# A change to a kernel

A Trainium2 kernel in raw Bass. Each change is traced through the code before it is run; then its result is given, and at the end why.

## The inputs

From the reference program:

~~~python
kernel_name = 'mk_seq_preln_d1_jaxref_r4_edf942'
_drawn_inputs = setup_inputs
def setup_inputs(seed: int=0):
    np.random.seed(seed)
    _w = jnp.asarray
    def _L0_attn_setup():
        import jax, jax.numpy as jnp
        import numpy as np
        import math
        B, S, D = (8, 512, 256)
        def _trunc_normal(key, shape, fan_in, fan_out):
            std = math.sqrt(2.0 / (fan_in + fan_out))
            return jax.random.truncated_normal(key, -3.0, 3.0, shape, jnp.float32) * std
        key = jax.random.key(seed)
        kx, kq, kk, kv, ko = jax.random.split(key, 5)
        return {'in_features': jax.random.normal(kx, (B, S, D), jnp.float32), 'Wq': _trunc_normal(kq, (D, D), D, D), 'Wk': _trunc_normal(kk, (D, D), D, D), 'Wv': _trunc_normal(kv, (D, D), D, D), 'Wo': _trunc_normal(ko, (D, D), D, D)}
    _L0_attn_in = _L0_attn_setup()
    def _L0_ffn_setup():
        import jax, jax.numpy as jnp
        import numpy as np
        E = 8
        D = 256
        H = 512
        TOP_K = 2
        key = jax.random.key(seed)
        k_x, k_g, k_w1, k_w2 = jax.random.split(key, 4)
        B, S = (4, 512)
        inp = {'input': jax.random.normal(k_x, (B, S, D), dtype=jnp.float32), 'Wg': jax.random.normal(k_g, (D, E), dtype=jnp.float32) * 0.02, 'W1': jax.random.normal(k_w1, (E, D, H), dtype=jnp.float32) * 0.02, 'b1': jnp.zeros((E, H), dtype=jnp.float32), 'W2': jax.random.normal(k_w2, (E, H, D), dtype=jnp.float32) * 0.02, 'b2': jnp.zeros((E, D), dtype=jnp.float32)}
        return inp
    _L0_ffn_in = _L0_ffn_setup()
    _d = {'L0_attn_in_features': _L0_attn_in['in_features'], 'L0_attn_Wq': _L0_attn_in['Wq'], 'L0_attn_Wk': _L0_attn_in['Wk'], 'L0_attn_Wv': _L0_attn_in['Wv'], 'L0_attn_Wo': _L0_attn_in['Wo'], 'L0_ffn_Wg': _L0_ffn_in['Wg'], 'L0_ffn_W1': _L0_ffn_in['W1'], 'L0_ffn_b1': _L0_ffn_in['b1'], 'L0_ffn_W2': _L0_ffn_in['W2'], 'L0_ffn_b2': _L0_ffn_in['b2']}
    _x0 = _d['L0_attn_in_features']
    _d['L0_attn_in_features'] = jax.random.normal(jax.random.fold_in(jax.random.key(seed), 1), (1, 4096, 256), dtype=_x0.dtype)
    del _x0
    return _d
def setup_inputs(seed=0):
    import zlib
    import numpy as np
    out = dict(_drawn_inputs(seed))
    spreads = {'L0_ffn_b1': (0.0, 0.365), 'L0_ffn_b2': (0.0, 0.1)}
    factors = {}
    for name, (base, spread) in spreads.items():
        noise = np.random.default_rng([zlib.crc32(name.encode()), seed]).standard_normal(out[name].shape)
        drawn = base * np.exp(spread * noise) if base else spread * noise
        out[name] = jnp.asarray(drawn.astype(out[name].dtype))
    for name, factor in factors.items():
        out[name] = (out[name] * factor).astype(out[name].dtype)
    return out
~~~

## The kernel

This version passes the check below. Parts that the changes do not touch are left out, as marked.

~~~python
from contextlib import ExitStack
import numpy as np
import concourse.bass as bass
from concourse import mybir
F32, F32R, I32, U32 = (mybir.dt.float32, mybir.dt.float32r, mybir.dt.int32, mybir.dt.uint32)
ALU, ACT, AX = mybir.AluOpType, mybir.ActivationFunctionType, mybir.AxisListType
P = 128
S, D, E, H = 4096, 256, 8, 512
DC, HC = D // P, H // P
QB = 512
NB = S // QB
TB = QB // P
NT = S // P
NP2 = NT // 2
SCALE = 1.0 / float(np.sqrt(D))
EPS = 1e-5
LOW = -3.0e38
REGION = S + P
ZERO_TILE = E * REGION
ROW = D + 4
C_TOK, C_E1, C_GD, C_G2 = D, D + 1, D + 2, D + 3
FT = 2 * S // P + E
# ... lines 23 to 28 stand in the diff
def moe_block(nc, x, wq, wk, wv, wo, wg, w1, b1, w2, b2, out):
    xg = nc.dram_tensor("xg_rows", (ZERO_TILE + P, ROW), F32, kind="Internal").ap()
    x_tiles = x[0].rearrange("(n p) d -> p n d", p=P)
    out_tiles = out.rearrange("(n p) d -> p n d", p=P)
    es = ExitStack()
    with es:
        def sb(name, shape, dt=F32, stack=es):
            return stack.enter_context(nc.sbuf_tensor(name, shape, dt))
        def sem(name):
            return es.enter_context(nc.semaphore(name))
        ident = sb("ident", [P, P])
        ones = sb("ones", [P, P])
        upper = sb("upper", [P, P])
        causal = sb("causal", [P, P])
        half_neg = sb("half_neg", [P, 2])
        iota_e = sb("iota_e", [P, E])
        lane = sb("lane", [P, 1])
        tok_ids = sb("tok_ids", [P, NT], I32)
        wg_sb = sb("wg_sb", [P, DC, E])
        cum = sb("cum", [P, E])
        pad_row = sb("pad_row", [P, ROW])
        tile_e = sb("tile_e", [P, FT])
        tab_rows = sb("tab_rows", [P, FT], I32)
# ... lines 52 to 62 left out
        v_hi, v_lo = (A(n, [P, NT, D], F32R) for n in ("v_hi", "v_lo"))
# ... lines 64 to 68 left out
        pt_hi, pt_lo = (A(n, [P, TB, P], F32R) for n in ("pt_hi", "pt_lo"))
# ... lines 70 to 100 left out
        B = lambda name, shape, dt=F32: sb(name, shape, dt, ff)
        w1_hi, w1_lo = (B(n, [P, E, DC, H], F32R) for n in ("w1_hi", "w1_lo"))
        w2_hi, w2_lo = (B(n, [P, E, HC, D], F32R) for n in ("w2_hi", "w2_lo"))
# ... lines 104 to 138 left out
        x2_ready, x2t_ps, x2t_sb, logits_ps = map(sem, ("x2_ready", "x2t_ps", "x2t_sb", "logits_ps"))
        top_chain, top_ready, hot_chain, hot_ready = map(sem, ("top_chain", "top_ready", "hot_chain", "hot_ready"))
        ex_ready, rank_ps, cum_ready, slot_chain, slots_ready = map(
            sem, ("ex_ready", "rank_ps", "cum_ready", "slot_chain", "slots_ready"))
# ... lines 143 to 146 left out
        w1_loaded = [sem(f"w1_loaded{e}") for e in range(E)]
        w2_loaded = [sem(f"w2_loaded{e}") for e in range(E)]
        fb_loaded, w1_hi_done, w2_hi_done, w1_done, w2_done = map(
            sem, ("fb_loaded", "w1_hi_done", "w2_hi_done", "w1_done", "w2_done"))
# ... lines 151 to 157 left out
        def over_blocks(eng, body):
            body(0)
            with eng.Fori(1, NB - 1) as qb:
                body(qb)
            body(NB - 1)
        def over_chunks(eng, qb, body):
            if isinstance(qb, int) and qb == 0:
                return
            with eng.Fori(0, qb) as kc:
                body(kc)
        def has_next(qb):
            return not (isinstance(qb, int) and qb == NB - 1)
        def tile(qb, j):
            return qb * TB + j
        def routed(qb, j, back):
            if isinstance(qb, int):
                t = tile(qb, j) - back
                return (t if t >= 0 else None), t % TB
            return tile(qb, j) - back, (j - back) % TB
        def apart(eng):
            eng.nop(nofuse=True)
        def word_registers(eng):
            return [eng.alloc_register(f"{w}_word_{eng.engine.name}") for w in ("last", "next")]
# ... lines 181 to 194 left out
        def _(sp):
            for n, w in enumerate((wq, wk, wv, wo)):
# ... lines 197 to 215 left out
            def load_ffn_first():
                sp.wait_ge(scores_saved, chunk0(NB, 0))
                for e in range(E):
                    sp.dma_start(w1_lo[:, e].bitcast(F32), w1[e].rearrange("(c p) n -> p c n", p=P)
                                 ).then_inc(w1_loaded[e], 16)
# ... lines 221 to 226 left out
            def body(qb):
                nxt = has_next(qb)
                if nxt:
                    load_pair(qb + 1, 0)
                    load_pair(qb + 1, 1)
                for j in range(TB):
                    t1, j1 = routed(qb, j, 1)
                    if nxt and j in (1, 2):
                        store_xt(qb + 1, j - 1)
                    if not nxt and j == TB - 1:
                        load_ffn_first()
                    if t1 is not None:
                        store_x1(t1, j1)
                    if nxt or j < TB - 1:
                        load_residual(tile(qb, j) + 1, (j + 1) % TB)
            over_blocks(sp, body)
            for i, e in enumerate(W2_ORDER):
                sp.wait_ge(pv_done, chunk0(NB - 1, TB - 1) + i + 1)
                sp.dma_start(w2_lo[:, e].bitcast(F32), w2[e].rearrange("(c p) n -> p c n", p=P)
                             ).then_inc(w2_loaded[e], 16)
            store_x1(NT - 1, TB - 1)
# ... lines 248 to 253 left out
            for k in range(4):
                sp.wait_ge(scattered[k], 32 * (NT // 4))
            for k in range(2):
                sp.wait_ge(added[k], 16)
                sp.wait_ge(x1_stored[k], 16 * (NT // 2))
# ... lines 259 to 267 left out
            with sp.Fori(1, FT // FU) as r:
# ... lines 269 to 273 left out
        def _(pe):
# ... lines 275 to 313 left out
            def values(nb, k):
# ... lines 315 to 318 left out
                elif not (isinstance(nb, int) and nb == 0):
# ... lines 320 to 336 left out
            def queries_rest(nb):
# ... lines 338 to 341 left out
                for m, bank in enumerate((ps_x, ps_v)):
# ... lines 343 to 354 left out
            def transpose_probs(n, blocks):
                pe.wait_ge(probs_ready, n + 1)
                for b in range(blocks):
# ... lines 358 to 361 left out
                    elif b == 1:
# ... lines 363 to 366 left out
                        pe.wait_ge(pt_done, 2 * n + (1 if blocks > 2 else 2))
                    if b == 2:
                        pe.wait_ge(pt_done, 2 * n + 2)
                    ins = three(ps_o[:, j % 2], [((pt_hi[:, b], pt_lo[:, b]),
                                                  (v_hi[:, v0 + b] if isinstance(v0, int) else
                                                   v_hi[:, bass.ds(v0 + b, 1), :].rearrange("p a d -> p (a d)"),
                                                   v_lo[:, v0 + b] if isinstance(v0, int) else
                                                   v_lo[:, bass.ds(v0 + b, 1), :].rearrange("p a d -> p (a d)")))],
                                start=first and b == 0, stop=b == blocks - 1, check=False)
                ins.then_inc(pv_done, 1)
            def transpose_x2(t, j):
                pe.wait_ge(x2_ready, t + 1)
                for c in range(DC):
                    ins = nc.tensor.transpose(ps_r[:, c * P:(c + 1) * P], rows[:, j, c * P:(c + 1) * P], ident[:])
                ins.then_inc(x2t_ps, 1)
            def logits(t):
                pe.wait_ge(x2t_sb, t + 1)
                for c in range(DC):
                    ins = nc.tensor.matmul(ps_r[:, D:D + E], x2t[:, c], wg_sb[:, c], start=(c == 0), stop=(c == DC - 1))
                ins.then_inc(logits_ps, 1)
            def rank(t):
                pe.wait_ge(hot_ready, t + 1)
# ... lines 389 to 400 stand in the diff
                if t5 is not None:
# ... lines 402 to 410 stand in the diff
            values(0, 0)
            transpose_pair(0, 1)
            values(0, 1)
            queries_first(0)
            queries_rest(0)
            pe.wait_ge(q_done, 1)
            scores(0, 0, 0, P)
            def body(qb):
                nxt = has_next(qb)
                for j in range(TB):
                    t, n0, n1 = tile(qb, j), chunk0(qb, j), chunk0(qb, j) + qb + 1
                    if nxt and j == 2:
                        values(qb + 1, 0)
                        transpose_pair(qb + 1, 1)
                    if nxt and j == 3:
                        values(qb + 1, 1)
                    routing(qb, j)
                    if nxt and j == 1:
                        transpose_pair(qb + 1, 0)
                    transpose_probs(n0, j + 1)
                    if j < TB - 1:
                        pe.wait_ge(q_done, 2 * qb + 2)
                        scores(n1, j + 1, qb * QB, (j + 2) * P)
                    elif nxt:
                        pe.wait_ge(q_done, 2 * (qb + 1) + 1)
                        scores(n1, 0, (qb + 1) * QB, P)
                        scores(n1 + 1, 0, qb * QB, QB)
                    pe.wait_ge(v_done, 2 * (qb + 1))
                    if not (isinstance(t, int) and t < 2):
                        pe.wait_ge(x1_done, t - 1)
                    weigh_values(n0, j, j + 1, qb * TB, True)
                    def chunk(kc):
                        transpose_probs(n0 + 1 + kc, TB)
                        if j < TB - 1:
                            scores(n1 + 1 + kc, j + 1, kc * QB, QB)
# ... lines 446 to 459 stand in the diff
            def transpose_rows(t, u, early):
                pe.wait_ge(xf_loaded[u], 16 * (t // FU + 1) if isinstance(t, int) else 16 * early)
                if not (isinstance(t, int) and t < 2):
                    pe.wait_ge(fx_done, t - 1)
                for c in range(DC):
                    ins = nc.tensor.transpose(ps[:, 2 + u % 2, c * P:(c + 1) * P], xf[:, u, c * P:(c + 1) * P], ident[:])
                ins.then_inc(fx_ps, 1)
            def up(t, u, e):
                pe.wait_ge(fx_done, t + 1)
                if not (isinstance(t, int) and t < 2):
                    pe.wait_ge(h_done, t - 1)
                w = lambda m, c: m[:, bass.ds(e, 1), c, :].rearrange("p a n -> p (a n)")
                three(ps[:, u % 2, :], [((fx_hi[:, u % 2, c], fx_lo[:, u % 2, c]), (w(w1_hi, c), w(w1_lo, c)))
                                        for c in range(DC)]).then_inc(h_ps, 1)
            def down(t, u, e):
                pe.wait_ge(ht_done, t + 1)
                if not (isinstance(t, int) and t < 2):
                    pe.wait_ge(y_biased, t - 1)
                w = lambda m, c: m[:, bass.ds(e, 1), c, :].rearrange("p a n -> p (a n)")
                three(ps[:, 6 + u % 2, 0:D], [((ht_hi[:, u % 2, c], ht_lo[:, u % 2, c]), (w(w2_hi, c), w(w2_lo, c)))
                                              for c in range(HC)]).then_inc(y_ps, 1)
            def transpose_h(t, u):
# ... lines 482 to 488 left out
            pe.wait_ge(w1_done, E)
            def turn(t, u, r):
# ... lines 491 to 493 left out
                if not (isinstance(t, int) and t < 2):
                    if isinstance(t, int) and t == 2:
                        pe.wait_ge(w2_done, E)
# ... lines 497 to 505 left out
            with pe.Fori(1, FT // FU - 1) as r:
# ... lines 507 to 517 left out
        def _(act):
# ... lines 519 to 525 left out
            def xs_high(nb, k):
# ... lines 527 to 531 left out
                elif not (isinstance(nb, int) and nb == 0):
# ... lines 533 to 562 left out
            def routing(qb, j):
                t2, _ = routed(qb, j, 2)
                if t2 is not None and (not isinstance(t2, int) or t2 < NT):
                    act.wait_ge(x2t_ps, t2 + 1)
                    if not (isinstance(t2, int) and t2 == 0):
                        act.wait_ge(logits_ps, t2)
                    copy(x2t[:].rearrange("p c n -> p (c n)"), ps_r[:, 0:D]).then_inc(x2t_sb, 1)
            def gate_exp(qb, j):
                t3, j3 = routed(qb, j, 3)
                if t3 is not None and (not isinstance(t3, int) or t3 < NT):
                    act.wait_ge(top_ready, t3 + 1)
                    k = j3 % 2
                    if not (isinstance(t3, int) and t3 < 2):
                        act.wait_ge(row_ready, t3 - 1)
                    nc.scalar.activation(ex[:, k:k + 1], top[:, k, 0:1], ACT.Exp, bias=top[:, k, 1:2],
                                         scale=-1.0).then_inc(ex_ready, 1)
# ... lines 579 to 591 left out
            def weights_high(hi, raw_at, loaded, done, e):
                act.wait_ge(loaded[e], 16)
                copy(hi[:, e].rearrange("p c n -> p (c n)"), raw_at[:, e].bitcast(F32).rearrange("p c n -> p (c n)")
                     ).then_inc(done, 1)
            def body(qb):
                nxt = has_next(qb)
                for j in range(TB):
                    n0 = chunk0(qb, j)
                    pt_high(n0, j + 1)
                    routing(qb, j)
                    if nxt and j == 1:
                        xs_high(qb + 1, 0)
                    if nxt and j == 2:
                        v_high(qb + 1, 0)
                        xs_high(qb + 1, 1)
                    if nxt and j == 3:
                        v_high(qb + 1, 1)
                    def chunk(kc):
                        exps(n0 + 1 + kc, j, s_sb[:, j % 2, bass.ds(kc * QB, QB)], QB, bass.ds(kc, 1))
                        pt_high(n0 + 1 + kc, TB)
                    if nxt or j < TB - 1:
                        over_chunks(act, qb, chunk)
                    else:
# ... lines 615 to 621 stand in the diff
                        diagonal_exps(qb + 1, 0)
                    if nxt and j == 2:
# ... lines 624 to 639 stand in the diff
            def fx_high(t, u):
                act.wait_ge(fx_ps, t + 1)
                if not (isinstance(t, int) and t < 2):
                    act.wait_ge(h_ps, t - 1)
                copy(fx_hi[:, u % 2].rearrange("p c n -> p (c n)"), ps[:, 2 + u % 2, 0:D]).then_inc(fx_hi_done, 1)
            def ht_high(t, u):
                act.wait_ge(ht_ps, t + 1)
                if not (isinstance(t, int) and t < 2):
                    act.wait_ge(y_ps, t - 1)
                nc.scalar.activation(ht_hi[:, u % 2].rearrange("p c n -> p (c n)"), ps[:, 4 + u % 2, :], ACT.Relu
                                     ).then_inc(ht_hi_done, 1)
            def y_gated(t, u, half):
                act.wait_ge(y_biased, t + 1)
                act.wait_ge(gate_ready, t + 1)
                if not (isinstance(t, int) and t < 2):
                    act.wait_ge(added[u % 2], 16 * (half + 1))
                nc.scalar.activation(y_sb[:, u % 2], y_b[:, u % 2], ACT.Copy, scale=gate[:, u:u + 1]).then_inc(y_done, 1)
            fx_high(0, 0)
            def turn(t, u, r):
                if not (isinstance(t, int) and t == FT - 1):
                    fx_high(t + 1, (u + 1) % FU)
                ht_high(t, u)
# ... lines 662 to 665 left out
            with act.Fori(1, FT // FU - 1) as r:
# ... lines 667 to 673 left out
        def _(dve):
# ... lines 675 to 718 left out
            def save_diagonal(n, qb, j):
                dve.wait_ge(scores_ps, n + 1)
                if not (isinstance(n, int) and n <= 1):
                    dve.wait_ge(probs_ready, chunk0(qb, j - 1) if j else chunk0(qb - 1, TB - 1))
                m = run_max[:, j % 2:j % 2 + 1]
                if j:
                    V.tensor_scalar(s_diag[:, j % 2, 0:j * P], ps_s[:, 0:j * P], 1.0, LOW, ALU.mult,
                                    ALU.max, accum_out=m).then_inc(diag_part, 1)
                    dve.wait_ge(diag_part, qb * (TB - 1) + j)
# ... lines 728 to 768 left out
            def x2_normalise(t, j, turn4):
                k = j % 2
                dve.wait_ge(rstd2_ready, t + 1)
                if not (isinstance(t, int) and t < 4):
                    dve.wait_ge(scattered[j], 32 * turn4)
                V.tensor_scalar(rows[:, j, 0:D], x1[:, k], mv2[:, k, 0:1], rstd2[:, k, 1:2], ALU.subtract, ALU.mult
                                ).then_inc(x2_ready, 1)
            def choose(t, j):
                k = j % 2
                dve.wait_ge(logits_ps, t + 1)
                if not (isinstance(t, int) and t < 2):
                    dve.wait_ge(hot_ready, t - 1)
                apart(dve)
                V.max(top[:, k], ps_r[:, D:D + E]).then_inc(top_chain, 1)
                dve.wait_ge(top_chain, t + 1)
                apart(dve)
                V.max_index(top_i[:, k], top[:, k], ps_r[:, D:D + E]).then_inc(top_ready, 1)
            def slots(t, j):
                k = j % 2
                dve.wait_ge(rank_ps, t + 1)
                dve.wait_ge(ex_ready, t + 1)
                if not (isinstance(t, int) and t < 2):
                    dve.wait_ge(row_ready, t - 1)
                for c in range(2):
                    V.tensor_tensor_reduce(junk[:, c], ps_r[:, D + 16:D + 16 + E], hot[:, k, c], 1.0, 0.0, ALU.mult,
                                           ALU.add, slot_f[:, k, c:c + 1])
                V.tensor_scalar(den[:, 0:1], ex[:, k:k + 1], 1.0, None, ALU.add).then_inc(slot_chain, 1)
                dve.wait_ge(slot_chain, t + 1)
                V.reciprocal(den[:, 1 + k:2 + k], den[:, 0:1]).then_inc(slots_ready, 1)
            def routing(qb, j):
                t2, _ = routed(qb, j, 2)
# ... lines 800 to 806 stand in the diff
                if t4 is not None:
                    slots(t4, j4)
            def t1_half(qb, j):
                return 2 * qb + (j - 1) // 2 + 1
            x_statistics(0, 0)
            x_normalise(0, 0)
            dve.wait_ge(wstage_hi, 2)
            low(wb_lo[:].rearrange("p c n -> p (c n)"), ps_x[:], wb_hi[:].rearrange("p c n -> p (c n)")
                ).then_inc(wstage_sb, 1)
            x_statistics(0, 1)
            xs_low(0, 0)
            x_normalise(0, 1)
            v_low(0, 0)
            xs_low(0, 1)
            v_low(0, 1)
            q_low_first(0)
            q_low_rest(0)
            dve.wait_ge(consts_ready, 1)
            save_diagonal(0, 0, 0)
            negate_max(0, 0, 1)
            def weights_low(lo, hi, hi_done, done, i, e):
                dve.wait_ge(hi_done, i + 1)
                flat = lambda m: m[:, e].rearrange("p c n -> p (c n)")
                V.tensor_tensor(flat(lo), flat(lo).bitcast(F32), flat(hi).bitcast(F32), ALU.subtract).then_inc(done, 1)
            def body(qb):
                nxt = has_next(qb)
                for j in range(TB):
                    t, n0, n1 = tile(qb, j), chunk0(qb, j), chunk0(qb, j) + qb + 1
                    t1, j1 = routed(qb, j, 1)
                    pt_low(n0, j + 1)
                    if j < TB - 1:
                        save_diagonal(n1, qb, j + 1)
                    elif nxt:
                        save_diagonal(n1, qb + 1, 0)
                        save_scores(n1 + 1, 0, qb * QB)
                    if nxt and j == 0:
                        x_statistics(qb + 1, 0)
                    if nxt and j == 1:
                        xs_low(qb + 1, 0)
                    if nxt and j == 2:
                        v_low(qb + 1, 0)
                        xs_low(qb + 1, 1)
                    if nxt and j == 3:
                        v_low(qb + 1, 1)
                    def chunk(kc):
                        pt_low(n0 + 1 + kc, TB)
                        if j < TB - 1:
                            save_scores(n1 + 1 + kc, j + 1, kc * QB)
                        elif nxt:
                            save_scores(n1 + 2 + kc, 0, kc * QB)
                    if not (isinstance(qb, int) and qb == 0):
                        chunk(0)
                    routing(qb, j)
                    if not (isinstance(qb, int) and qb < 2):
                        chunk(1)
                    if t1 is not None:
                        attention_out(t1, j1, n0, t1_half(qb, j))
                    if nxt and j == 1:
                        x_normalise(qb + 1, 1)
# ... lines 866 to 872 stand in the diff
                    if j < TB - 1:
# ... lines 874 to 880 stand in the diff
                        x_statistics(qb + 1, 1)
                    if nxt and j == 2:
                        q_low_first(qb + 1)
                    if nxt and j == 3:
                        q_low_rest(qb + 1)
            body(0)
            body(1)
            body(2)
            with dve.Fori(3, NB - 1) as qb:
# ... lines 890 to 904 stand in the diff
                ins.then_inc(tab_chain, 1)
                dve.wait_ge(tab_chain, link_n[0])
            dve.wait_ge(counts_ps, 1)
            V.tensor_copy(pad_slot[:], ps_s[:, 0:E]).then_inc(pads_ready, 1)
            link(V.scalar_tensor_tensor(cnt[:, 0], iota_e[:], -float(REGION), ps_s[:, 0:E], ALU.mult, ALU.add))
            link(V.tensor_scalar(cnt[:, 1], cnt[:, 0], 1.0 / P, (P - 1.0) / P - 127.5 / 256, ALU.mult, ALU.add))
            link(V.tensor_copy(cnt_i[:], cnt[:, 1]))
            link(V.tensor_copy(cnt[:, 2], cnt_i[:]))
            link(V.tensor_tensor_scan(cnt[:, 3], ones[:, 0:E], cnt[:, 2], 0.0, ALU.mult, ALU.add))
            over_t = lambda ap: ap[:, None, :].to_broadcast([P, FT, E])
            link(V.tensor_tensor(past[:], iota_t[:, :, None].to_broadcast([P, FT, E]), over_t(cnt[:, 3]), ALU.is_ge))
            V.tensor_reduce(tmpf[:, 0, :], past[:], AX.X, ALU.add)
            link(V.tensor_scalar(cnt[:, 1], cnt[:, 2], -float(P), float(REGION), ALU.mult, ALU.add))
            V.tensor_tensor(past_tiles[:], past[:], over_t(cnt[:, 2]), ALU.mult)
            link(V.tensor_tensor(past[:], past[:], over_t(cnt[:, 1]), ALU.mult))
            link(V.tensor_reduce(tmpf[:, 1, :], past[:], AX.X, ALU.add))
            link(V.scalar_tensor_tensor(tmpf[:, 1, :], iota_t[:], float(P), tmpf[:, 1, :], ALU.mult, ALU.add))
            V.tensor_scalar(tile_e[:], tmpf[:, 0, :], E - 1.0, None, ALU.min)
            link(V.tensor_scalar(tmpf[:, 1, :], tmpf[:, 1, :], float(ZERO_TILE), None, ALU.min))
            V.tensor_copy(tab_rows[:], tmpf[:, 1, :]).then_inc(tab_ready, 1)
            link(V.tensor_tensor(digit[:], digit[:], tile_e[:].rearrange("p (r u) -> p r u", u=FU), ALU.mult))
            link(V.tensor_reduce(cnt_w[:], digit[:], AX.X, ALU.add))
            V.tensor_copy(tab_words[:], cnt_w[:]).then_inc(tab_ready, 1)
            V.tensor_reduce(tmpf[:, 1, :], past_tiles[:], AX.X, ALU.add)
            link(V.tensor_scalar(tmpf[:, 0, :], tmpf[:, 0, :], float(E), float(FT), ALU.is_ge, ALU.mult))
            link(V.tensor_tensor(tmpf[:, 1, :], tmpf[:, 0, :], tmpf[:, 1, :], ALU.add))
            link(V.tensor_tensor(tmpf[:, 1, :], tmpf[:, 1, :], iota_t[:], ALU.min))
            V.tensor_copy(fence[:], tmpf[:, 1, :]).then_inc(tab_ready, 1)
            def add_b1(t, u, e):
                dve.wait_ge(h_ps, t + 1)
                if not (isinstance(t, int) and t < 2):
                    dve.wait_ge(ht_ps, t - 1)
                V.tensor_tensor(h_sb[:, u % 2], ps[:, u % 2, :],
                                b1_sb[:, bass.ds(e, 1), :].rearrange("p a n -> p (a n)"), ALU.add).then_inc(h_done, 1)
            def fx_low(t, u):
                dve.wait_ge(fx_hi_done, t + 1)
                low(fx_lo[:, u % 2].rearrange("p c n -> p (c n)"), ps[:, 2 + u % 2, 0:D],
                    fx_hi[:, u % 2].rearrange("p c n -> p (c n)")).then_inc(fx_done, 1)
            def ht_low(t, u):
                dve.wait_ge(ht_hi_done, t + 1)
                V.scalar_tensor_tensor(ht_lo[:, u % 2].rearrange("p c n -> p (c n)"), ps[:, 4 + u % 2, :], 0.0,
                                       ht_hi[:, u % 2].rearrange("p c n -> p (c n)").bitcast(F32), ALU.max,
                                       ALU.subtract).then_inc(ht_done, 1)
            def add_b2(t, u, e):
                dve.wait_ge(y_ps, t + 1)
                if not (isinstance(t, int) and t < 2):
# ... lines 951 to 957 stand in the diff
            dve.wait_ge(fb_loaded, 32)
            def turn(t, u):
                add_b1(t, u, expert(words, u))
                if not (isinstance(t, int) and t == FT - 1):
                    fx_low(t + 1, (u + 1) % FU)
                if not (isinstance(t, int) and t < 2):
                    add_b2(t - 2, (u - 2) % FU, expert(words, u - 2))
                ht_low(t, u)
            regs = word_registers(dve)
            load_word(dve, regs, 0)
            dve.reg_mov(regs[0], regs[1])
            words = next_words(dve, regs)
            load_word(dve, regs, 1)
            for u in range(FU):
                turn(u, u)
            with dve.Fori(1, FT // FU - 1) as r:
                words = next_words(dve, regs)
                for u in range(FU):
                    turn(r * FU + u, u)
                    if u == FU // 2:
                        load_word(dve, regs, r + 1)
            words = next_words(dve, regs)
# ... lines 980 to 984 left out
        def _(pool):
# ... lines 986 to 1010 left out
            link(G.iota(tok_ids[:], pattern=[[P, NT]], base=0, channel_multiplier=1))
# ... lines 1012 to 1032 left out
            def x1_rsqrt(t, j):
                k = j % 2
                pool.wait_ge(x1_stats, t + 1)
                if not (isinstance(t, int) and t < 2):
                    pool.wait_ge(x2_ready, t - 1)
                G.tensor_tensor(rstd2[:, k, 1:2], rstd2[:, k, 0:1], half_neg[:, 0:1], ALU.pow).then_inc(rstd2_ready, 1)
            def one_hots(t, j):
                k = j % 2
                pool.wait_ge(top_ready, t + 1)
                if not (isinstance(t, int) and t == 0):
                    add_choices(t - 1)
                if not (isinstance(t, int) and t < 2):
                    pool.wait_ge(slots_ready, t - 1)
                apart(pool)
                G.tensor_copy(top_f[:, k], top_i[:, k, 0:2]).then_inc(hot_chain, 1)
                pool.wait_ge(hot_chain, 3 * t + 1)
                apart(pool)
                G.tensor_copy(rows[:, j, C_E1:C_E1 + 1], top_f[:, k, 0:1])
                for c in range(2):
                    G.tensor_scalar(hot[:, k, c], iota_e[:], top_f[:, k, c:c + 1], None, ALU.is_equal
                                    ).then_inc(hot_chain, 1)
                pool.wait_ge(hot_chain, 3 * t + 3)
                G.tensor_tensor(mask[:], hot[:, k, 0], hot[:, k, 1], ALU.add).then_inc(hot_ready, 1)
# ... lines 1056 to 1060 left out
            def prepare_row(t, j):
                k = j % 2
                pool.wait_ge(slots_ready, t + 1)
                apart(pool)
                G.tensor_tensor(rows[:, j, C_G2:C_G2 + 1], ex[:, k:k + 1], den[:, 1 + k:2 + k], ALU.mult
                                ).then_inc(row_chain, 1)
                G.tensor_copy(slot_i[:, j], slot_f[:, k])
                G.tensor_copy(rows[:, j, C_TOK:C_TOK + 1].bitcast(I32), tok_ids[:, bass.ds(t, 1)])
                pool.wait_ge(row_chain, t + 1)
                apart(pool)
                G.tensor_scalar(rows[:, j, C_GD:C_GD + 1], rows[:, j, C_G2:C_G2 + 1], -2.0, 1.0, ALU.mult, ALU.add
                                ).then_inc(row_ready, 1)
            def scatter(t, j):
                pool.wait_ge(row_ready, t + 1)
                apart(pool)
                for c in range(2):
                    G.indirect_dma_start(out=xg, out_offset=bass.IndirectOffsetOnAxis(ap=slot_i[:, j, c:c + 1].bitcast(U32), axis=0),
                                         in_=rows[:, j, :], in_offset=None).then_inc(scattered[j], 16)
            def body(qb):
                nxt = has_next(qb)
                for j in range(TB):
                    if nxt and j < 2:
                        x_rsqrt(qb + 1, j)
                    t1, j1 = routed(qb, j, 1)
                    t3, j3 = routed(qb, j, 3)
                    t4, j4 = routed(qb, j, 4)
                    if t3 is not None:
                        one_hots(t3, j3)
                    if t1 is not None:
                        x1_rsqrt(t1, j1)
                    if t4 is not None:
# ... lines 1092 to 1105 stand in the diff
            def read_columns(t, u, r):
                pool.wait_ge(xf_loaded[u], 16 * (r + 1))
                if not (isinstance(t, int) and t < FU):
                    pool.wait_ge(y_done, t - FU + 1)
                apart(pool)
                G.tensor_copy(dest[:, u:u + 1], xf[:, u, C_TOK:C_TOK + 1].bitcast(I32))
                G.tensor_copy(e_now[:, u:u + 1], tile_e[:, bass.ds(t, 1)]).then_inc(meta_chain, 1)
                pool.wait_ge(meta_chain, 3 * t + 1)
                apart(pool)
                G.tensor_scalar(gsel[:, u:u + 1], xf[:, u, C_E1:C_E1 + 1], e_now[:, u:u + 1], None, ALU.is_equal
                                ).then_inc(meta_chain, 1)
                pool.wait_ge(meta_chain, 3 * t + 2)
                G.tensor_tensor(gsel[:, u:u + 1], gsel[:, u:u + 1], xf[:, u, C_GD:C_GD + 1], ALU.mult).then_inc(meta_chain, 1)
                pool.wait_ge(meta_chain, 3 * t + 3)
                G.tensor_tensor(gate[:, u:u + 1], gsel[:, u:u + 1], xf[:, u, C_G2:C_G2 + 1], ALU.add).then_inc(gate_ready, 1)
            def add_rows(t, u):
                pool.wait_ge(y_done, t + 1)
                pool.wait_ge(gate_ready, t + 1)
                before = pool.value_load(fence[0:1, bass.ds(t, 1)], min_val=0, max_val=FT)
                for k in range(2):
                    pool.wait_ge(added[k], ((before + (1 - k)) >> 1) * 16 + 16)
                apart(pool)
# ... lines 1128 to 1135 left out
            with pool.Fori(1, FT // FU) as r:
# ... lines 1137 to 1159 left out
~~~

## The check

Each version is built for the chip and then run in the instruction-level simulator with its race detector on. The run must end, and the outputs must be finite and agree with the reference within bounds. A version can fail by a data race, a semaphore race, a deadlock, NaN or inf, wrong values, a read of memory that it has not written, or a refusal by the build. The simulator fills memory that was never written with NaN and refuses most reads of bytes that still belong to an earlier tile. The race detector takes semaphore waits and drains, with what follows from them, as order. Queue order serves between TensorE's matmuls and transposes, except in the row-tile case below; on another engine it does not order a compute instruction's write after an earlier compute instruction's read, whatever the distance. It also counts as data races, when nothing orders them, two engines on one PSUM bank and 32-partition quadrant, reads included; two matmuls from different row tiles of one tiling mode into one bank and quadrant; and two Pool instructions in which different Q7 cores both read or both write the same 16 partitions, the cores being counted from each operand's start partition. A wait on an engine's compute instruction covers its earlier compute instructions. Most reads of SBUF or PSUM bytes last written under another tensor's name are refused, padding included.

## Change 1, to the kernel above

~~~diff
--- before.py
+++ after.py
@@ -23,6 +23,7 @@
 E_BITS = E.bit_length() - 1
 FU = 8
 W2_ORDER = (E - 1,) + tuple(range(E - 1))
+LAST_PARTS = ((0, 4), (4, 6), (6, NB - 1))
 OUT_ROWS = S + P
 def chunk0(qb, j):
     return 2 * qb * (qb + 1) + j * (qb + 1)
@@ -389,12 +390,12 @@
                 nc.tensor.matmul(ps_r[:, D + 16:D + 16 + E], upper[:], mask[:], start=True, stop=False)
                 nc.tensor.matmul(ps_r[:, D + 16:D + 16 + E], ones[:], cum[:], start=False, stop=True
                                  ).then_inc(rank_ps, 1)
-            def routing(qb, j):
+            def routing(qb, j, last=NT - 1):
                 t2, j2 = routed(qb, j, 2)
                 t3, _ = routed(qb, j, 3)
                 t4, _ = routed(qb, j, 4)
                 t5, _ = routed(qb, j, 5)
-                if t3 is not None and (not isinstance(t3, int) or t3 < NT):
+                if t3 is not None:
                     pe.wait_ge(x2t_sb, t3 + 1)
                 if t4 is not None:
                     pe.wait_ge(top_ready, t4 + 1)
@@ -402,9 +403,9 @@
                     pe.wait_ge(slots_ready, t5 + 1)
                 if t4 is not None:
                     rank(t4)
-                if t3 is not None and (not isinstance(t3, int) or t3 < NT):
+                if t3 is not None:
                     logits(t3)
-                if t2 is not None and (not isinstance(t2, int) or t2 < NT):
+                if t2 is not None and (not isinstance(t2, int) or t2 <= last):
                     transpose_x2(t2, j2)
             pe.wait_ge(wstage_sb, 3)
             transpose_pair(0, 0)
@@ -446,14 +447,27 @@
                         elif nxt:
                             scores(n1 + 2 + kc, 0, kc * QB, QB)
                         weigh_values(n0 + 1 + kc, j, TB, kc * TB, False)
-                    over_chunks(pe, qb, chunk)
+                    if nxt or j < TB - 1:
+                        over_chunks(pe, qb, chunk)
+                    else:
+                        for step, (kc0, kc1) in enumerate(LAST_PARTS):
+                            with pe.Fori(kc0, kc1) as kc:
+                                chunk(kc)
+                            if step < 2:
+                                routing(NB, step, NT - 2)
                     if nxt and j == 2:
                         queries_first(qb + 1)
                     if nxt and j == 3:
                         queries_rest(qb + 1)
             over_blocks(pe, body)
-            for j in range(4):
-                routing(NB, j)
+            pe.wait_ge(top_ready, NT - 1)
+            pe.wait_ge(slots_ready, NT - 2)
+            rank(NT - 2)
+            pe.wait_ge(slots_ready, NT - 1)
+            transpose_x2(NT - 1, TB - 1)
+            logits(NT - 1)
+            pe.wait_ge(top_ready, NT)
+            rank(NT - 1)
             nc.tensor.matmul(ps_s[:, 0:E], ones[:], mask[:], start=True, stop=False)
             nc.tensor.matmul(ps_s[:, 0:E], ones[:], cum[:], start=False, stop=True).then_inc(counts_ps, 1)
             pe.wait_ge(tab_ready, 2)
@@ -615,7 +629,13 @@
                         for kc in range(NB - 1):
                             exps(n0 + 1 + kc, j, s_sb[:, j % 2, kc * QB:(kc + 1) * QB], QB, slice(kc, kc + 1))
                             weights_high(w1_hi, w1_lo, w1_loaded, w1_hi_done, kc)
+                            if kc == LAST_PARTS[1][0]:
+                                routing(NB, 0)
                             pt_high(n0 + 1 + kc, TB)
+                            if kc == LAST_PARTS[0][1] - 2:
+                                gate_exp(qb, j)
+                            if kc == LAST_PARTS[1][1] - 1:
+                                gate_exp(NB, 0)
                     if j < TB - 1:
                         diagonal_exps(qb, j + 1)
                     elif nxt:
@@ -624,16 +644,17 @@
                         q_high_first(qb + 1)
                     if nxt and j == 3:
                         q_high_rest(qb + 1)
-                    gate_exp(qb, j)
+                    if nxt or j < TB - 1:
+                        gate_exp(qb, j)
             over_blocks(act, body)
-            for j in range(4):
-                routing(NB, j)
-                if j < 3:
-                    gate_exp(NB, j)
-                if j == 0:
-                    weights_high(w1_hi, w1_lo, w1_loaded, w1_hi_done, E - 1)
-                for e in W2_ORDER[2 * j:2 * j + 2]:
-                    weights_high(w2_hi, w2_lo, w2_loaded, w2_hi_done, e)
+            gate_exp(NB, 1)
+            weights_high(w1_hi, w1_lo, w1_loaded, w1_hi_done, E - 1)
+            routing(NB, 1)
+            for e in W2_ORDER[:2]:
+                weights_high(w2_hi, w2_lo, w2_loaded, w2_hi_done, e)
+            gate_exp(NB, 2)
+            for e in W2_ORDER[2:]:
+                weights_high(w2_hi, w2_lo, w2_loaded, w2_hi_done, e)
             act.wait_ge(pads_ready, 1)
             for e in range(E // 2, E):
                 pad(act, e)
@@ -800,7 +821,7 @@
                 t3, j3 = routed(qb, j, 3)
                 t4, j4 = routed(qb, j, 4)
                 live = lambda t: t is not None and (not isinstance(t, int) or t < NT)
-                if live(t2) and live(t3):
+                if live(t2) and (not isinstance(qb, int) or tile(qb, j) <= NT):
                     dve.wait_ge(x2t_sb, t2 + 1)
                 if live(t3):
                     choose(t3, j3)
@@ -866,7 +887,14 @@
                     if not nxt and j == TB - 1:
                         for kc in range(2, NB - 1):
                             chunk(kc)
-                            weights_low(w1_lo, w1_hi, w1_hi_done, w1_done, kc - 2, kc - 2)
+                            if kc == 2:
+                                x2_normalise(t1, j1, qb)
+                            if kc == LAST_PARTS[1][0]:
+                                routing(NB, 0)
+                            if kc == LAST_PARTS[2][0]:
+                                routing(NB, 1)
+                            else:
+                                weights_low(w1_lo, w1_hi, w1_hi_done, w1_done, kc - 2, kc - 2)
                     elif not (isinstance(qb, int) and qb <= 2):
                         with dve.Fori(2, qb) as kc:
                             chunk(kc)
@@ -874,7 +902,7 @@
                         negate_max(t + 1, j + 1, n1 + qb + 1)
                     elif nxt:
                         negate_max(t + 1, 0, n1 + qb + 2)
-                    if t1 is not None:
+                    if t1 is not None and (nxt or j < TB - 1):
                         x2_normalise(t1, j1, qb if j >= 1 else qb - 1)
                     if nxt and j == 0:
                         x_normalise(qb + 1, 0)
@@ -890,15 +918,16 @@
                 body(qb)
             body(NB - 1)
             attention_out(NT - 1, TB - 1, chunk0(NB, 0), NT // 2)
+            slots(NT - 2, TB - 2)
             x2_normalise(NT - 1, TB - 1, NB - 1)
-            for j in range(4):
-                routing(NB, j)
-                if j == 0:
-                    for e in range(E - 3, E):
-                        weights_low(w1_lo, w1_hi, w1_hi_done, w1_done, e, e)
-                elif j < 3:
-                    for i in (2 * j - 2, 2 * j - 1):
-                        weights_low(w2_lo, w2_hi, w2_hi_done, w2_done, i, W2_ORDER[i])
+            for e in (E - 4, E - 3):
+                weights_low(w1_lo, w1_hi, w1_hi_done, w1_done, e, e)
+            dve.wait_ge(x2t_sb, NT)
+            choose(NT - 1, TB - 1)
+            for e in (E - 2, E - 1):
+                weights_low(w1_lo, w1_hi, w1_hi_done, w1_done, e, e)
+            weights_low(w2_lo, w2_hi, w2_hi_done, w2_done, 0, W2_ORDER[0])
+            slots(NT - 1, TB - 1)
             link_n = [0]
             def link(ins):
                 link_n[0] += 1
@@ -951,7 +980,7 @@
                     dve.wait_ge(y_done, t - 1)
                 V.tensor_tensor(y_b[:, u % 2], ps[:, 6 + u % 2, 0:D],
                                 b2_sb[:, bass.ds(e, 1), :].rearrange("p a n -> p (a n)"), ALU.add).then_inc(y_biased, 1)
-            for i in range(4, E):
+            for i in range(1, E):
                 if i == E - 2:
                     fx_low(0, 0)
                 weights_low(w2_lo, w2_hi, w2_hi_done, w2_done, i, W2_ORDER[i])
@@ -1092,14 +1121,17 @@
                         prepare_row(t4, j4)
                         scatter(t4, j4)
             over_blocks(pool, body)
-            x1_rsqrt(NT - 1, TB - 1)
-            for j in range(4):
-                t3, j3 = routed(NB, j, 3)
-                t4, j4 = routed(NB, j, 4)
-                if t3 < NT:
-                    one_hots(t3, j3)
-                prepare_row(t4, j4)
-                scatter(t4, j4)
+            one_hots(NT - 3, 1)
+            prepare_row(NT - 4, 0)
+            scatter(NT - 4, 0)
+            one_hots(NT - 2, 2)
+            x1_rsqrt(NT - 1, 3)
+            prepare_row(NT - 3, 1)
+            scatter(NT - 3, 1)
+            one_hots(NT - 1, 3)
+            for t in (NT - 2, NT - 1):
+                prepare_row(t, t % TB)
+                scatter(t, t % TB)
             for k in range(2):
                 pool.wait_ge(x1_stored[k], 16 * (NT // 2))
             pool.wait_ge(tab_ready, 3)
~~~

### Trace

1. Hunks in order.
 - `LAST_PARTS` splits chunks 0..6 into 0-3, 4-5, 6.
 - TensorE `routing` gains `last` and loses its `t3 < NT` test. It touches `ps_r`, `x2t_ps`, `logits_ps`, `rank_ps`.
 - The last block's chunk loop becomes three loops with `routing(NB, 0..1, 30)` between them. The tail is written out for tiles 30 and 31.
 - ScalarE: `routing(NB, 0)`, `gate_exp(7,3)` and `gate_exp(NB,0)` move into its chunk loop; the tail is reordered.
 - VectorE: the `x2t_sb` wait's condition changes. `x2_normalise(30)`, `routing(NB,0)` and `routing(NB,1)` move into the chunk loop; `weights_low` calls are re-dealt.
 - Pool: the tail is written out, with `x1_rsqrt(31)` later.

2. Numbers. The last pass is qb=7, j=3, t=31, n0=chunk0(7,3)=112+24=136. The diagonal is n=136, chunks are 137..143. `routing(7,3)` on TensorE does rank(27), logits(28), transpose_x2(29). `routing(8,0,30)` does rank(28), logits(29), transpose_x2(30). `routing(8,1,30)` does rank(29), logits(30) and no transpose, since 31 > 30. The tail does rank(30), transpose(31), logits(31), rank(31). Every tile occurs once and in order, so each counter keeps its meaning.

3. Could two engines meet in the bank of `ps_r`? The Trainium skill's PSUM page says engines on one bank and quadrant collide even at different addresses, so each handover is needed.
 - Before rank(28): `x2t_sb`≥30, `top_ready`≥29, `slots_ready`≥28, so copy(29), choose(28) and slots(27) are over.
 - After transpose_x2(30), ScalarE copies on `x2t_ps`≥31. VectorE's `routing(NB,0)` has tile 32 ≤ 32, waits `x2t_sb`≥31, then runs choose(29) and slots(28).
 - `routing(8,1)` on TensorE waits `x2t_sb`≥31, `top_ready`≥30, `slots_ready`≥29: all three readers are over.

4. VectorE's `routing(NB,1)` has tile 33, so the `x2t_sb` wait is gone. Does choose(30) then overlap TensorE or ScalarE? It waits `logits_ps`≥31, the last `ps_r` write of that routing. TensorE's next `ps_r` write stands behind `top_ready`≥31 and `slots_ready`≥30, and ScalarE's next copy needs `x2t_ps`≥32. The bank belongs to VectorE alone.

5. Tail. rank(30), then `slots_ready`≥31 holds transpose_x2(31) until slots(30) has read. The copy waits `x2t_ps`≥32; logits(31) waits `x2t_sb`≥32; VectorE also waits `x2t_sb`≥32 before choose(31); rank(31) follows `top_ready`≥32. Each access has one predecessor and a wait on it.

6. The changed `x2t_sb` condition also acts at qb=0, j=2: t2=0 is live and t3 is None, so VectorE now waits `x2t_sb`≥1 where it did not. Deadlock? x2_normalise(0) ran at (0,1), so transpose_x2(0) in TensorE's `routing(0,2)` is fed. That routing precedes `transpose_probs(n0, 3)`, whose product VectorE's `pt_low(n0, 3)` needs before its own routing anyway. ScalarE's copy comes directly after `pt_high`. No cycle. For integers qb from 1 to 7 and for register qb the wait is the old one.

7. Deadlock in the last pass, by chunk.
 - TensorE before chunk 4 needs `x2_ready`≥31. VectorE gives it after `chunk(2)`, from Pool's x1_rsqrt(30), which stands behind one_hots(28). That needs choose(28), done in VectorE's `routing(7,3)` after chunk 0.
 - ScalarE at kc=4 waits `x2t_ps`≥31 before `pt_high(141)`; TensorE issues that transpose before chunk 4. VectorE's own routing(NB,0) follows `pt_low(141)`. Consistent.
 - `gate_exp(7,3)` at kc=2 (t3=28) needs `top_ready`≥29 and `row_ready`≥27, that is prepare_row(26) from Pool's (7,2).
 - `gate_exp(NB,0)` at kc=5 (t3=29) needs choose(29), after VectorE's chunk 4, and `row_ready`≥28 from prepare_row(27).
 - TensorE before chunk 6 needs slots(28), with `ex_ready`≥29 given at kc=2, and hot_ready 30 from Pool's one_hots(29), the first tail call.

8. Deadlock in the tails. Pool: one_hots(29), row 28, one_hots(30) on `top_ready`≥31, x1_rsqrt(31), row 29, one_hots(31). VectorE: attention_out(31), slots(30), x2_normalise(31). slots(30) needs rank(30), hence one_hots(30), which stands before x1_rsqrt(31); and `ex_ready`≥31 from `gate_exp(NB,1)` with `row_ready`≥29, row 28. x1_rsqrt(31) needs only `x1_stats`≥32 and `x2_ready`≥30. prepare_row(29) needs `slots_ready`≥30, already given. `gate_exp(NB,2)` needs choose(31) and `row_ready`≥30 (row 29). slots(31) gets `ex_ready` 32 from it. The chain closes without a loop.

9. Write after read on VectorE, where queue order does not serve.
 - `den[:, 0:1]` and `junk` in slots(30): it waits `rank_ps`≥31, and rank(30) waited `slots_ready`≥30. slots(31) inherits `slots_ready`≥31, slots(29) inherits 29.
 - `top[:, k]` in choose(30): max_index(28) is behind `hot_ready`≥29, which followed `top_ready`≥29; ScalarE's exp(28) is behind slots(28)'s `ex_ready`≥29. For choose(31), slots(29) waited `ex_ready`≥30.
 - `rows[:, 2]` in x2_normalise(30, 2, 7): `scattered[2]`≥224 means seven tiles, the last being 26. The argument equals the old one for j≥1.

10. Weights. VectorE now does w1 e=0..3 at kc=2..5, none at kc=6, then 4,5 and 6,7: eight `w1_done`. w2 is index 0, then `range(1, E)`: eight `w2_done`. Each `hi_done` count follows ScalarE's order. w1 7 stands before ScalarE's `routing(NB,1)`, so VectorE's e=7 is fed; W2_ORDER[0] precedes `gate_exp(NB,2)`, so nothing waits backwards.

11. `weights_high` for w1 7 now follows only `gate_exp(NB,1)`, which can run while `weigh_values(143)` still reads `v` and `pt`. Does `w1_hi[7]` lie over either? The layout of the two stacks is left out. Printed facts: `w1_loaded[e]` follows `scores_saved`, and w1_hi 0..6 are already written while `v` and `pt` are live. `w2_lo` loads, not w1, step with `pv_done`, 4 KiB per expert against 4 KiB per four `v` tiles. No printed line puts w1_hi on live bytes. w2_hi is first written after `x2t_ps`≥32, hence after all weighing was issued, and behind `w2_loaded`, which follows `pv_done`.

12. TensorE accumulates `ps_o` across the split loops. `weigh_values(..., False)` keeps its flag, and the routing matmuls clear bits only in `ps_r`'s bank, assuming separate banks as in every earlier pass, where a group also spanned chunks. Loop bounds (0,4),(4,6),(6,7) cover 0..6 once.

13. Forecast: the riskiest new access is choose(30) reading `ps_r` without the `x2t_sb` wait; `logits_ps`≥31 together with the transpose postponed behind `slots_ready`≥31 closes it. The unseen overlay under `w1_hi[7]` is the residual doubt. The version should pass.

Verdict before the run: it passes the check (chance of passing: 86 in 100).

### Result

The version passed the check.

## Why change 1 passed

A near version deadlocked:

~~~text
DeadlockException: Deadlock detected!
simulate(): machine quiescent with 5 timeline(s) still parked — deadlock:
  Core 0: DVE waits for ACT, ACT waits for DVE.
  The program has branches, so an instruction said to be still to come may never run.
  Core 0: DVE is stuck at I-7044 (EventSemaphore, just before kernel.py:803): x2t_sb (Sem141) is 31 and must be >= 32. ACT I-4906 (TensorCopy, kernel.py:583) would add 1, but comes 4 instructions after I-4900, where ACT is stuck.
[cut]
~~~

From that version to this one:

~~~diff
--- before.py
+++ after.py
@@ -822,5 +822,5 @@
                 t4, j4 = routed(qb, j, 4)
                 live = lambda t: t is not None and (not isinstance(t, int) or t < NT)
-                if live(t2) and live(t3):
+                if live(t2) and (not isinstance(qb, int) or tile(qb, j) <= NT):
                     dve.wait_ge(x2t_sb, t2 + 1)
                 if live(t3):
~~~

The place most easily broken is VectorE's `routing(NB, 1)`, moved into the last block's chunk loop. Its t2 is 31 and its t3 is 30, so the old test `live(t2) and live(t3)` makes VectorE wait for `x2t_sb` ≥ 32 before choose(30).

That increment is ScalarE's copy of tile 31. It needs transpose_x2(31), which needs `x2_ready` ≥ 32. VectorE gives that only in `x2_normalise(NT - 1, ...)`, after the loop.

The near version stopped there: VectorE at `x2t_sb` 31 of 32, with ScalarE stuck shortly before the copy. ScalarE's wait is likely `top_ready` ≥ 31 in `gate_exp(NB, 1)`, which the blocked choose(30) would have met.

`tile(qb, j) <= NT` drops the wait at tile 33 and keeps it at tile 32, where transpose_x2(30) is issued. Before the change, `x2_normalise(NT - 1, ...)` preceded all tail routing, so the old wait could be met.

The deciding rule comes from the code: a queue must not wait for work fed by its own later instruction.

Dropping the wait opens no bank conflict. choose(30) waits for `logits_ps` ≥ 31, and TensorE's next `ps_r` write is behind `top_ready` ≥ 31 and `slots_ready` ≥ 30.

The trace in hindsight. Step 4 decided it, with step 8: it saw the wait vanish at tile 33 and showed that choose(30) still has `ps_r` to itself. It tested the removal as a race and did not say that keeping the wait would deadlock, which the near run adds. 

Step 11 rested on the left-out layout under `w1_hi`, and step 12 on separate banks for `ps_o` and `ps_r`. Routing matmuls inside an open `ps_o` group are new in this change. The pass settles both doubts for the simulator only; a chip run was not run.

To carry over. When a software-pipelined tail stage is moved ahead of the instruction that feeds its last item, recheck each wait's index condition for that item: a wait that was already met may now depend on the same queue's later work, and where it guarded accesses to one PSUM bank and quadrant, dropping it requires that other waits or drains, with what follows from them, still order those accesses.
